# Rescheduling of DMA stores, loads and second-layer weight preparation across three phases of a two-layer graph attention and aggregation kernel

A Trainium2 kernel in raw Bass, reviewed for correctness before it was run.

## The reference

~~~python
import numpy as np
import jax
import jax.numpy as jnp
def _softmax(x, axis=-1):
    return jax.nn.softmax(x, axis=axis)
def _gelu(x):
    return jax.nn.gelu(x, approximate=True)
def _silu(x):
    return jax.nn.silu(x)
def _sigmoid(x):
    return jax.nn.sigmoid(x)
def _layernorm(x, axis=-1, eps=1e-05):
    m = jnp.mean(x, axis=axis, keepdims=True)
    v = jnp.var(x, axis=axis, keepdims=True)
    return (x - m) / jnp.sqrt(v + eps)
def _scatter_add(tgt, idx, src, axis=0):
    return tgt.at[idx].add(src)
def _segment_sum(src, seg, n):
    return jax.ops.segment_sum(src, seg, n)
kernel_name = 'mk_adj_resnorm_d2_adj_r2_97ec63'
def setup_inputs(seed: int=0):
    np.random.seed(seed)
    _w = jnp.asarray
    def _rec_inputs():
        import jax
        import jax.numpy as jnp
        _gk = jax.random.key(seed)
        x = 7.22e-05 + 1 * jax.random.normal(jax.random.fold_in(_gk, 1), (4096, 512), jnp.float32)
        _w = (1.0 + jnp.arange(4096, dtype=jnp.float32)) ** (-0.5)
        _w = _w / _w.mean()
        _pij = jnp.clip(0.000488281 * _w[:, None] * _w[None, :], 0.0, 1.0)
        _a = jax.random.uniform(jax.random.fold_in(_gk, 2), (4096, 4096)) < _pij
        _af = _a.astype(jnp.float32)
        adj = _af
        return (x, adj)
    x, adj = _rec_inputs()
    def _L0_gnn_setup():
        import jax, jax.numpy as jnp
        import numpy as np
        N = 4096
        D = 512
        key = jax.random.key(seed)
        ks = jax.random.split(key, 13)
        w_scale = 1.0 / np.sqrt(D)
        inp = {'query': jax.random.normal(ks[0], (N, D), dtype=jnp.float32), 'key': jax.random.normal(ks[1], (N, D), dtype=jnp.float32), 'value': jax.random.normal(ks[2], (N, D), dtype=jnp.float32), 'adj_matrix': jax.random.randint(ks[3], (N, N), 0, 2).astype(jnp.float32), 'Wq': jax.random.normal(ks[4], (D, D), dtype=jnp.float32) * w_scale, 'bq': jax.random.normal(ks[5], (D,), dtype=jnp.float32) * 0.01, 'Wk': jax.random.normal(ks[6], (D, D), dtype=jnp.float32) * w_scale, 'bk': jax.random.normal(ks[7], (D,), dtype=jnp.float32) * 0.01, 'Wv': jax.random.normal(ks[8], (D, D), dtype=jnp.float32) * w_scale, 'bv': jax.random.normal(ks[9], (D,), dtype=jnp.float32) * 0.01, 'Wm': jax.random.normal(ks[10], (D, D), dtype=jnp.float32) * w_scale, 'bm': jax.random.normal(ks[11], (D,), dtype=jnp.float32) * 0.01}
        return inp
    _L0_gnn_all = _L0_gnn_setup()
    _L0_gnn_in = {k: v for k, v in _L0_gnn_all.items() if k in ('key', 'value', 'Wq', 'bq', 'Wk', 'bk', 'Wv', 'bv', 'Wm', 'bm')}
    del _L0_gnn_all
    def _L1_gnn_setup():
        import jax, jax.numpy as jnp
        import numpy as np
        N = 4096
        D_IN = 512
        D_OUT = 512
        key = jax.random.key(seed)
        k1, k2, k3, k4 = jax.random.split(key, 4)
        features = jax.random.normal(k1, (N, D_IN), dtype=jnp.float32)
        adj = jax.random.uniform(k2, (N, N), dtype=jnp.float32)
        W = jax.random.normal(k3, (D_OUT, D_IN), dtype=jnp.float32) * (1.0 / np.sqrt(D_IN))
        b = jax.random.normal(k4, (D_OUT,), dtype=jnp.float32) * 0.01
        return {'features': features, 'adj': adj, 'W': W, 'b': b}
    _L1_gnn_all = _L1_gnn_setup()
    _L1_gnn_in = {k: v for k, v in _L1_gnn_all.items() if k in ('W', 'b')}
    del _L1_gnn_all
    return {'x': x, 'adj': adj, 'L0_gnn_key': _L0_gnn_in['key'], 'L0_gnn_value': _L0_gnn_in['value'], 'L0_gnn_Wq': _L0_gnn_in['Wq'], 'L0_gnn_bq': _L0_gnn_in['bq'], 'L0_gnn_Wk': _L0_gnn_in['Wk'], 'L0_gnn_bk': _L0_gnn_in['bk'], 'L0_gnn_Wv': _L0_gnn_in['Wv'], 'L0_gnn_bv': _L0_gnn_in['bv'], 'L0_gnn_Wm': _L0_gnn_in['Wm'], 'L0_gnn_bm': _L0_gnn_in['bm'], 'L1_gnn_W': _L1_gnn_in['W'], 'L1_gnn_b': _L1_gnn_in['b']}
def reference(x, adj, L0_gnn_key, L0_gnn_value, L0_gnn_Wq, L0_gnn_bq, L0_gnn_Wk, L0_gnn_bk, L0_gnn_Wv, L0_gnn_bv, L0_gnn_Wm, L0_gnn_bm, L1_gnn_W, L1_gnn_b):
    import jax
    import jax.numpy as jnp
    def _L0_gnn_ref(query, key, value, adj_matrix, Wq, bq, Wk, bk, Wv, bv, Wm, bm):
        import jax, jax.numpy as jnp
        import numpy as np
        N = 4096
        D = 512
        q = query @ Wq.T + bq
        k = key @ Wk.T + bk
        v = value @ Wv.T + bv
        scale = q.shape[0] ** 0.5
        scores = jnp.einsum('nd,md->nm', q, k) / scale
        adj_scores = scores * adj_matrix
        adj_scores = jnp.where(jnp.abs(adj_scores) < 1e-05, -1000000000.0, adj_scores)
        prob = jax.nn.softmax(adj_scores, axis=-1)
        x = jnp.einsum('nm,md->nd', prob, v)
        return x @ Wm.T + bm
    def _L1_gnn_ref(features, adj, W, b):
        import jax, jax.numpy as jnp
        import numpy as np
        N = 4096
        D_IN = 512
        D_OUT = 512
        agg = adj @ features
        out = jnp.einsum('nd,od->no', agg, W) + b
        return jax.nn.relu(out)
    x = _layernorm(x + _L0_gnn_ref(x, L0_gnn_key, L0_gnn_value, adj, L0_gnn_Wq, L0_gnn_bq, L0_gnn_Wk, L0_gnn_bk, L0_gnn_Wv, L0_gnn_bv, L0_gnn_Wm, L0_gnn_bm), axis=-1)
    x = _layernorm(x + _L1_gnn_ref(x, adj, L1_gnn_W, L1_gnn_b), axis=-1)
    return x
_drawn_inputs = setup_inputs
def setup_inputs(seed=0):
    import zlib
    import numpy as np
    out = dict(_drawn_inputs(seed))
    spreads = {}
    factors = {'L0_gnn_bq': 59.846,
     'L0_gnn_bk': 64.0,
     'L0_gnn_bv': 4.564,
     'L0_gnn_bm': 4.379,
     'L1_gnn_b': 8.0}
    for name, (base, spread) in spreads.items():
        noise = np.random.default_rng([zlib.crc32(name.encode()), seed]).standard_normal(out[name].shape)
        drawn = base * np.exp(spread * noise) if base else spread * noise
        out[name] = jnp.asarray(drawn.astype(out[name].dtype))
    for name, factor in factors.items():
        out[name] = (out[name] * factor).astype(out[name].dtype)
    return out
~~~

## The kernel before

This version passed the check below.

Parts that the change does not touch are left out, as marked.

~~~python
import concourse.bass as bass
from concourse import mybir
from contextlib import ExitStack
fp32 = mybir.dt.float32
f32r = mybir.dt.float32r
fp16 = mybir.dt.float16
bf16 = mybir.dt.bfloat16
ALU = mybir.AluOpType
ACT = mybir.ActivationFunctionType
AX = mybir.AxisListType
HI, LO = 0, 1
PASSES = ((HI, HI), (LO, HI), (HI, LO))
def wait(eng, sem, value):
    if not isinstance(value, int) or value > 0:
        eng.wait_ge(sem, value)
def attention_then_aggregation(nc, x, adj, key, value, wq, bq, wk, bk, wv, bv, wm, bm, w1, b1, out):
    N, D = x.shape
    P = 128
    KD = D // P
    NT = N // P
    HALF = N // 2
    MT = HALF // P
    C = 512
    MC = HALF // C
    TC = C // P
    SCALE = 1.0 / float(N) ** 0.5
    EPS_SCORE = 1e-5
    MASKED = -1e9
    EPS_LN = 1e-5
    ctx = ExitStack()
    def sb(scope, name, shape, dt):
        return scope.enter_context(nc.sbuf_tensor(name, shape, dt))
    def sem(name):
        return ctx.enter_context(nc.semaphore(name))
    t_dram = nc.dram_tensor("t_dram", [NT, P, 2 * D], fp32).ap()
    kt_dram = nc.dram_tensor("kt_dram", [P, 2, KD, HALF], fp32).ap()
    vp_dram = nc.dram_tensor("vp_dram", [P, 2, MT, D], fp32).ap()
    o_dram = nc.dram_tensor("o_dram", [N, D], fp32).ap()
    adj_bf = nc.dram_tensor("adj_bf", [N, N], bf16).ap()
    z_dram = nc.dram_tensor("z_dram", [N, D], fp32).ap()
    with ctx:
        ps = ctx.enter_context(nc.psum_tensor("ps", [P, 8, C], fp32))
# ... lines 43 to 49 left out
        KT = sb(resident, "KT", [P, 2, KD, HALF], f32r)
        VP = sb(resident, "VP", [P, 2, MT, D], f32r)
# ... lines 52 to 74 left out
        with nc.Block() as block:
# ... lines 76 to 132 left out
            def _(act):
# ... lines 134 to 139 left out
                for d in range(KD):
                    act.wait_ge(s_amm, d + 1)
                    nc.scalar.activation(Aq[:, HI, d, :], ps[:, d, :], ACT.Copy, scale=SCALE).then_inc(s_ahi, 1)
                act.wait_ge(s_rmm, 3)
                for e in range(KD):
                    act.wait_ge(s_wmt, e + 1)
                    nc.scalar.activation(wb[:, e, :], ps[:, e, :], ACT.Copy).then_inc(s_wmc, 1)
                for d in range(KD):
                    act.wait_ge(s_vmm, d + 1)
                    nc.scalar.activation(Wvm[:, HI, d, :], ps[:, 4 + d, :], ACT.Copy).then_inc(s_vhi, 1)
            @block.vector
            def _(dve):
                for d in range(KD):
                    dve.wait_ge(s_ahi, d + 1)
                    nc.vector.scalar_tensor_tensor(out=Aq[:, LO, d, :], in0=ps[:, d, :], scalar=SCALE,
                                                   in1=Aq[:, HI, d, :].bitcast(fp32), op0=ALU.mult,
                                                   op1=ALU.subtract).then_inc(s_alo, 1)
                dve.wait_ge(s_rmm, 3)
                nc.vector.tensor_scalar(bq_k[:, :], ps[:, 4, :], SCALE, None, ALU.mult).then_inc(s_rout, 1)
                nc.vector.tensor_scalar(bk_q[:, :], ps[:, 5, :], SCALE, None, ALU.mult).then_inc(s_rout, 1)
                nc.vector.tensor_scalar(bqbk[:, :], ps[:, 6, 0:1], SCALE, None, ALU.mult).then_inc(s_rout, 1)
                for d in range(KD):
                    dve.wait_ge(s_vhi, d + 1)
                    nc.vector.tensor_tensor(Wvm[:, LO, d, :], ps[:, 4 + d, :], Wvm[:, HI, d, :].bitcast(fp32),
                                            ALU.subtract).then_inc(s_vlo, 1)
                dve.wait_ge(s_bmm, 1)
                dve.wait_ge(s_bm, 16)
# ... lines 167 to 186 left out
        BA, BB, BC = 0, 2, 4
# ... lines 188 to 199 left out
        with nc.Block() as block:
            @block.sync
            def _(sp):
                def kv_loads(i, section):
                    half = (1 - section) * HALF
                    for b in range(2):
                        g = section * MT + 2 * i + b
                        wait(sp, k_tr, g - 1)
                        sp.dma_start(rows_a[:, b, :], key[bass.ds(half + (2 * i + b) * P, P), :]).then_inc(a_in[b], 16)
                        wait(sp, v_tr, g - 1)
                        sp.dma_start(rows_b[:, b, :], value[bass.ds(half + (2 * i + b) * P, P), :]).then_inc(b_in[b], 16)
                def x_loads(i):
                    for b in range(2):
                        g = 2 * i + b
                        wait(sp, x_tr, g - 1)
                        wait(sp, c_sum, g - 1)
                        sp.dma_start(rows_a[:, b, :], x[bass.ds(g * P, P), :]).then_inc(a_in[b], 16)
                kv_loads(0, 0)
                with sp.Fori(1, MT // 2) as i:
                    kv_loads(i, 0)
                sp.wait_ge(k_tr, MT)
                x_loads(0)
                per = NT // 2 // MC
                for c in range(MC):
                    with sp.Fori(max(per * c, 1), per * (c + 1)) as i:
                        x_loads(i)
                    sp.wait_ge(vp_lo, TC * (c + 1))
                    sp.dma_start(vp_dram[:, :, c * TC:(c + 1) * TC, :],
                                 VP[:, :, c * TC:(c + 1) * TC, :].bitcast(fp32)).then_inc(vp_st, 16)
                sp.wait_ge(x_tr, NT)
                sp.wait_ge(c_sum, NT)
                kv_loads(0, 1)
                with sp.Fori(1, MT // 2) as i:
                    kv_loads(i, 1)
            @block.tensor
            def _(pe):
                def kv_project(g, b):
                    pe.wait_ge(vt_lo, g + 1)
                    wait(pe, vp_lo, g - 1)
                    project(BC + b, b, Wvm).then_inc(v_mm, 1)
                def kv_step(i, section, first):
                    for b in range(2):
                        g = section * MT + 2 * i + b
                        pe.wait_ge(a_in[b], 16 * (section * (MT // 2 + NT // 2) + i + 1))
                        wait(pe, k_lo, g - 1)
                        transposes(BA + b, rows_a, b).then_inc(k_tr, 1)
                        pe.wait_ge(b_in[b], 16 * (section * MT // 2 + i + 1))
                        wait(pe, vt_lo, g - 1)
                        transposes(BB + b, rows_b, b).then_inc(v_tr, 1)
                        if not (first and b == 0):
# ... lines 250 to 256 left out
                def x_step(g, b, i):
                    if i is not None:
                        pe.wait_ge(a_in[b], 16 * (MT // 2 + i + 1))
                        wait(pe, xt_lo, g - 1)
                        transposes(BA + b, rows_a, b).then_inc(x_tr, 1)
                    if not isinstance(g, int) or 1 <= g <= NT:
                        pe.wait_ge(xt_lo, g)
                        wait(pe, t_add, g - 2)
                        project(BC + 1 - b, 1 - b, Aq).then_inc(t_mm, 1)
                    if not isinstance(g, int) or g >= 2:
                        pe.wait_ge(t_add, g - 1)
                        wait(pe, t_lo, g - 3)
                        transposes(BB + b, t_full, b).then_inc(t_tr, 1)
                pe.wait_ge(s_ident, 2)
                kv(0)
                pe.wait_ge(k_lo, MT)
                pe.wait_ge(vp_lo, MT)
                for i in range(2):
                    for b in range(2):
# ... lines 276 to 286 left out
            def _(act):
                def kv_value_out(g, tile, b):
                    act.wait_ge(v_mm, g + 1)
                    nc.scalar.activation(VP[:, HI, tile, :], ps[:, BC + b, :], ACT.Copy).then_inc(vp_hi, 1)
                def kv_step(i, section, first):
                    for b in range(2):
# ... lines 293 to 295 left out
                        nc.scalar.activation(KT[:, HI, :, bass.ts(tile, P)],
                                             ps[:, BA + b, :].rearrange("p (k n) -> p k n", n=P),
                                             ACT.Copy).then_inc(k_hi, 1)
                        act.wait_ge(v_tr, g + 1)
                        wait(act, v_mm, g - 1)
                        nc.scalar.activation(srcT[:, b, HI, :], ps[:, BB + b, :], ACT.Copy).then_inc(vt_hi, 1)
                        if not (first and b == 0):
                            kv_value_out(g - 1, tile - 1, 1 - b)
# ... lines 304 to 309 left out
                def x_step(g, b, inside):
                    if inside:
                        act.wait_ge(x_tr, g + 1)
                        wait(act, t_mm, g - 1)
                        nc.scalar.activation(srcT[:, b, HI, :], ps[:, BA + b, :], ACT.Copy).then_inc(xt_hi, 1)
                    if not isinstance(g, int) or g >= 2:
                        act.wait_ge(t_tr, g - 1)
                        return True
                    return False
                kv(0)
                act.wait_ge(v_mm, MT)
                for b in range(2):
                    x_step(b, b, True)
                for b in range(2):
                    x_step(2 + b, b, True)
                    nc.scalar.activation(t_split[:, b, 0:D], ps[:, BB + b, :], ACT.Copy).then_inc(t_hi, 1)
                with act.Fori(2, NT // 2) as i:
                    for b in range(2):
                        x_step(2 * i + b, b, True)
                        act.wait_ge(t_st[b], 16 * (i - 1))
                        nc.scalar.activation(t_split[:, b, 0:D], ps[:, BB + b, :], ACT.Copy).then_inc(t_hi, 1)
                for b in range(2):
                    x_step(NT + b, b, False)
                    act.wait_ge(t_st[b], 16 * (NT // 2 - 1))
                    nc.scalar.activation(t_split[:, b, 0:D], ps[:, BB + b, :], ACT.Copy).then_inc(t_hi, 1)
                act.wait_ge(kt_st, 32 * MC)
                act.wait_ge(vp_st, 16 * MC)
                kv(1)
            @block.vector
            def _(dve):
                def kv_value_out(g, tile, b):
                    dve.wait_ge(vp_hi, g + 1)
                    nc.vector.tensor_tensor(VP[:, LO, tile, :], ps[:, BC + b, :], VP[:, HI, tile, :].bitcast(fp32),
                                            ALU.subtract).then_inc(vp_lo, 1)
                def kv_step(i, section, first):
                    for b in range(2):
                        tile = 2 * i + b
                        g = section * MT + tile
                        dve.wait_ge(k_hi, g + 1)
                        nc.vector.tensor_tensor(KT[:, LO, :, bass.ts(tile, P)],
                                                ps[:, BA + b, :].rearrange("p (k n) -> p k n", n=P),
                                                KT[:, HI, :, bass.ts(tile, P)].bitcast(fp32),
                                                ALU.subtract).then_inc(k_lo, 1)
                        dve.wait_ge(vt_hi, g + 1)
                        nc.vector.tensor_tensor(srcT[:, b, LO, :], ps[:, BB + b, :], srcT[:, b, HI, :].bitcast(fp32),
                                                ALU.subtract).then_inc(vt_lo, 1)
                        if not (first and b == 0):
                            kv_value_out(g - 1, tile - 1, 1 - b)
# ... lines 358 to 363 left out
                def x_step(g, b, i):
                    if i is not None:
                        dve.wait_ge(xt_hi, g + 1)
                        nc.vector.tensor_tensor(srcT[:, b, LO, :], ps[:, BA + b, :], srcT[:, b, HI, :].bitcast(fp32),
                                                ALU.subtract).then_inc(xt_lo, 1)
                        wait(dve, c_out, g - 1)
                        nc.vector.tensor_tensor_reduce(out=xu[:, :], in0=rows_a[:, b, :], in1=bk_q[:, :], scale=1.0,
                                                       scalar=bqbk[:, 0:1], op0=ALU.mult, op1=ALU.add,
                                                       accum_out=c_tmp[:, b:b + 1]).then_inc(c_sum, 1)
                    if not isinstance(g, int) or 1 <= g <= NT:
                        dve.wait_ge(t_mm, g)
                        wait(dve, t_tr, g - 2)
                        nc.vector.tensor_tensor(t_full[:, 1 - b, :], ps[:, BC + 1 - b, :], bq_k[:, :],
                                                ALU.add).then_inc(t_add, 1)
                    if i is not None:
                        dve.wait_ge(c_sum, g + 1)
                        nc.vector.tensor_copy(c_all[:, bass.ds(g, 1)], c_tmp[:, b:b + 1]).then_inc(c_out, 1)
                    if not isinstance(g, int) or g >= 2:
                        dve.wait_ge(t_hi, g - 1)
                        nc.vector.tensor_tensor(t_split[:, b, D:2 * D], ps[:, BB + b, :],
                                                t_split[:, b, 0:D].bitcast(fp32), ALU.subtract).then_inc(t_lo, 1)
                kv(0)
                for i in range(2):
                    for b in range(2):
                        x_step(2 * i + b, b, i)
                with dve.Fori(2, NT // 2) as i:
                    for b in range(2):
                        x_step(2 * i + b, b, i)
                for b in range(2):
                    x_step(NT + b, b, None)
                kv(1)
            @block.gpsimd
            def _(pool):
                for c in range(MC):
                    pool.wait_ge(k_lo, TC * (c + 1))
                    for s in (HI, LO):
                        pool.dma_start(kt_dram[:, s, :, c * C:(c + 1) * C],
                                       KT[:, s, :, c * C:(c + 1) * C].bitcast(fp32)).then_inc(kt_st, 16)
                with pool.Fori(0, NT // 2) as i:
                    for b in range(2):
                        pool.wait_ge(t_lo, 2 * i + b + 1)
                        pool.dma_start(t_dram[2 * i + b, :, :], t_split[:, b, :].bitcast(fp32)).then_inc(t_st[b], 16)
                for b in range(2):
                    pool.wait_ge(t_st[b], 16 * (NT // 2))
        work.close()
        prep.close()
        work = ExitStack()
        adj_rows = sb(work, "adj_rows", [P, 2, HALF], fp32)
        prob = sb(work, "prob", [P, 2, HALF], fp32)
        small = sb(work, "small", [P, 2, C], fp32)
# ... lines 414 to 438 left out
        s_max, s_exp, s_keep, s_c = sem("s_max"), sem("s_exp"), sem("s_keep"), sem("s_c")
        p_use, s_mv = sem("p_use"), sem("s_mv")
        p_tr, p_hi, p_lo, o_mm = [sem(n) for n in ("p_tr", "p_hi", "p_lo", "o_mm")]
        ab_st = [sem("ab_st%d" % b) for b in range(2)]
        o_out = sem("o_out")
        o_st = [sem("o_st%d" % b) for b in range(2)]
        m_step, m_w, xb = sem("m_step"), sem("m_w"), sem("xb")
        BS, BP, BO = 0, 4, 6
        with nc.Block() as block:
            @block.sync
            def _(sp):
                def loads(g, n, b, half):
                    if not isinstance(g, int) or g >= 2:
                        sp.wait_ge(ab_st[b], 8 * (g - b))
                    sp.dma_start(adj_rows[:, b, :], adj[bass.ds(n * P, P), half * HALF:(half + 1) * HALF])\
                      .then_inc(adj_in[b], 16)
                    wait(sp, s_mm, MC * (g - 1))
                    sp.dma_start(t_in[:, b, :, :].rearrange("p s d -> p (s d)").bitcast(fp32), t_dram[n, :, :])\
                      .then_inc(q_in[b], 16)
                def loads_x_o(n, b):
                    sp.dma_start(x_in[:, b, :], x[bass.ds(n * P, P), :]).then_inc(xo_in[b], 16)
                    sp.dma_start(o_in[:, b, :], o_dram[bass.ds(n * P, P), :]).then_inc(xo_in[b], 16)
                def store(g, n, b, half):
                    sp.wait_ge(o_out, g + 1)
                    dst = z_dram if half == 1 else o_dram
                    sp.dma_start(dst[bass.ds(n * P, P), :], z_out[:, b, :]).then_inc(o_st[b], 16)
                for n in range(3):
                    loads(n, n, n % 2, 0)
                with sp.Fori(1, NT // 2 - 1) as i:
                    for b in range(2):
                        loads(2 * i + b + 1, 2 * i + b + 1, 1 - b, 0)
                        store(2 * i + b - 2, 2 * i + b - 2, b, 0)
                loads(NT - 1, NT - 1, 1, 0)
                for n in (NT - 4, NT - 3):
                    store(n, n, n % 2, 0)
                sp.wait_ge(s_mm, MC * NT)
                for c in range(MC):
                    sp.dma_start(KT[:, :, :, c * C:(c + 1) * C].rearrange("p s k n -> p (s k) n").bitcast(fp32),
                                 kt_dram[:, :, :, c * C:(c + 1) * C].rearrange("p s k n -> p (s k) n"))\
                      .then_inc(kt_in[c], 16)
                loads(NT, 0, 0, 1)
                store(NT - 2, NT - 2, 0, 0)
                loads(NT + 1, 1, 1, 1)
                sp.wait_ge(o_mm, NT)
                for c in range(MC):
                    sp.dma_start(VP[:, :, c * TC:(c + 1) * TC, :].bitcast(fp32),
                                 vp_dram[:, :, c * TC:(c + 1) * TC, :]).then_inc(vp_in[c], 16)
                store(NT - 1, NT - 1, 1, 0)
                for b in range(2):
                    sp.wait_ge(o_st[b], 16 * (NT // 2))
                for b in range(2):
                    loads_x_o(b, b)
                loads(NT + 2, 2, 0, 1)
                with sp.Fori(1, NT // 2 - 1) as i:
                    for b in range(2):
                        loads(NT + 2 * i + b + 1, 2 * i + b + 1, 1 - b, 1)
                        store(NT + 2 * i + b - 2, 2 * i + b - 2, b, 1)
                        loads_x_o(2 * i + b, b)
                loads(2 * NT - 1, NT - 1, 1, 1)
                for n in (NT - 4, NT - 3):
                    store(NT + n, n, n % 2, 1)
                    loads_x_o(n + 2, n % 2)
                for b in range(2):
                    store(2 * NT - 2 + b, NT - 2 + b, b, 1)
                for b in range(2):
                    sp.wait_ge(o_st[b], 16 * NT)
            @block.gpsimd
            def _(pool):
                for half in range(2):
                    with pool.Fori(0, NT // 2) as i:
                        for b in range(2):
                            pool.wait_ge(s_adj, MC * (half * NT + 2 * i + b + 1))
                            pool.dma_start(adj_bf[bass.ds((2 * i + b) * P, P), half * HALF:(half + 1) * HALF],
                                           adj_rows[:, b, :]).then_inc(ab_st[b], 16)
                for b in range(2):
                    pool.wait_ge(ab_st[b], 16 * NT)
            @block.tensor
            def _(pe):
                def scores(g, b, c):
                    wait(pe, s_adj, MC * (g - 1) + c + 1)
                    n = 0
                    for s, m in PASSES:
                        for k in range(KD):
# ... lines 522 to 524 left out
                            n += 1
                    last.then_inc(s_mm, 1)
                def turn(g, b, r):
                    if r == 0:
                        pe.wait_ge(s_exp, g + 1)
                    wait(pe, p_lo, MC * g + r - 1)
                    for j in range(TC):
                        m = r * TC + j
# ... lines 533 to 535 left out
                def weigh(g, b, r):
                    if r == 0:
                        wait(pe, o_out, g - 1)
                    pe.wait_ge(p_lo, MC * g + r + 1)
                    for j in range(TC):
# ... lines 541 to 545 left out
                def step(g, b, i, half, make, use):
                    if make:
                        pe.wait_ge(q_in[b], 16 * (half * NT // 2 + i + 1))
                    for c in range(MC):
                        if make:
# ... lines 551 to 573 left out
            def _(act):
                def magnitude(g, b, c):
                    act.wait_ge(s_adj, MC * g + c + 1)
                    wait(act, s_mask, MC * g + c - 1)
                    nc.scalar.activation(small[:, c % 2, :], prob[:, b, c * C:(c + 1) * C], ACT.Abs).then_inc(s_abs, 1)
                def exponentials(g, b):
                    act.wait_ge(s_max, g + 1)
                    wait(act, s_keep, g - 1)
                    nc.scalar.activation(prob[:, b, :], prob[:, b, :], ACT.Exp, bias=nmax[:, b:b + 1],
                                         accum_out=rsum[:, b:b + 1]).then_inc(s_exp, 1)
                def turned(g, r):
                    act.wait_ge(p_tr, MC * g + r + 1)
                    slot_free(g, r)
                    nc.scalar.activation(probT[:, r % 2, HI, :], ps[:, BP + r % 2, :], ACT.Copy).then_inc(p_hi, 1)
                def slot_free(g, r):
                    if r >= 2:
# ... lines 590 to 762 left out
        WT = sb(work, "WT", [P, 2, KD, D], f32r)
# ... lines 764 to 769 left out
        QUARTER = N // 4
        QT = QUARTER // P
        adjT = sb(work, "adjT", [P, 4, QT, C], bf16)
        G = sb(work, "G", [P, 2, KD, C], f32r)
# ... lines 774 to 789 left out
        f_mm, f_out = sem("f_mm"), sem("f_out")
        zf_in = [sem("zf_in%d" % b) for b in range(2)]
        f_x1, f_sum, f_bn = sem("f_x1"), sem("f_sum"), sem("f_bn")
        f_var, f_std, f_res = sem("f_var"), sem("f_std"), sem("f_res")
        f_mv, f_rstd = sem("f_mv"), sem("f_rstd")
        out_st = [sem("out_st%d" % b) for b in range(2)]
        BG, BF = 0, 6
        NB = N // C
        FIRST_F, NEXT_F = 2, 3
        with nc.Block() as block:
            @block.sync
            def _(sp):
                sp.dma_start(w_raw[:, :, :], w1.rearrange("(o p) e -> p o e", p=P)).then_inc(w_in, 16)
                sp.dma_start(b1_rep[:, :], b1.rearrange("(a n) -> a n", a=1).to_broadcast([P, D])).then_inc(b1_in, 16)
                def z_group(i, b):
                    wait(sp, x1_lo, TC * (2 * i + b - 1))
                    sp.dma_start(z_in[:, b, :, :],
                                 z_dram[bass.ds((2 * i + b) * C, C), :].rearrange("(k p) d -> p k d", p=P))\
                      .then_inc(zg_in[b], 16)
                def adj_quarter(nb, q):
                    sp.dma_start_transpose(adjT[:, q, :, :], adj_bf[bass.ds(nb * C, C), q * QUARTER:(q + 1) * QUARTER])\
                      .then_inc(aq_in[q], 16)
                for i in range(NB // 2):
                    for b in range(2):
                        z_group(i, b)
                    adj_quarter(0, i)
                with sp.Fori(1, NB) as nb:
                    for q in range(4):
                        if q < 3:
                            sp.wait_ge(a_use, 3 * (nb - 1) + q + 1)
                        else:
                            sp.wait_ge(g_mm, KD * nb)
                        adj_quarter(nb, q)
            @block.tensor
            def _(pe):
                pe.wait_ge(w_in, 16)
                for e in range(KD):
                    for o in range(KD):
                        last = nc.tensor.transpose(ps[:, e, o * P:(o + 1) * P], w_raw[:, o, e * P:(e + 1) * P], ident[:, :])
                    last.then_inc(w_tr, 1)
                def aggregate(nb, m):
                    q = m // QT
                    if m % QT == 0:
                        pe.wait_ge(aq_in[q], 16 * (nb + 1))
                    for d in range(KD):
                        if m == 0:
                            wait(pe, g_lo, KD * (nb - 1) + d + 1)
                        for s in (HI, LO):
                            last = nc.tensor.matmul(ps[:, BG + d, :], X1[:, s, m, d * P:(d + 1) * P], adjT[:, q, m % QT, :],
                                                    start=(m == 0 and s == HI), stop=(m == NT - 1 and s == LO))
                        if m == NT - 1:
                            last.then_inc(g_mm, 1)
                    if m % QT == QT - 1 and m < NT - 1:
                        last.then_inc(a_use, 1)
                def output(nb, k):
                    pe.wait_ge(g_lo, KD * (nb + 1))
                    wait(pe, f_out, TC * nb + max(k - 1, 0))
                    n = 0
                    for s, w in PASSES:
                        for d in range(KD):
                            last = nc.tensor.matmul(ps[:, BF + k % 2, :], G[:, s, d, k * P:(k + 1) * P], WT[:, w, d, :],
                                                    start=(n == 0), stop=(n == 3 * KD - 1))
                            n += 1
                    last.then_inc(f_mm, 1)
                def rows(nb, outputs):
                    for m in range(NT):
                        if outputs is None:
                            pe.wait_ge(x1_lo, m + 1)
                        aggregate(nb, m)
                        if outputs is not None and m >= FIRST_F and (m - FIRST_F) % NEXT_F == 0 \
                                and (m - FIRST_F) // NEXT_F < TC:
                            output(outputs, (m - FIRST_F) // NEXT_F)
                pe.wait_ge(w_lo, KD)
                rows(0, None)
                rows(1, 0)
                with pe.Fori(2, NB) as nb:
                    rows(nb, nb - 1)
                for k in range(TC):
                    output(NB - 1, k)
            @block.scalar
            def _(act):
                act.wait_ge(n_var, 1)
                nc.scalar.activation(std[:, :, :], std[:, :, :], ACT.Sqrt).then_inc(n_std, 1)
                for e in range(KD):
                    act.wait_ge(w_tr, e + 1)
                    nc.scalar.activation(WT[:, HI, e, :], ps[:, e, :], ACT.Copy).then_inc(w_hi, 1)
                def x1_tiles(i):
                    for b in range(2):
                        for k in range(TC):
                            n = TC * (2 * i + b) + k
                            act.wait_ge(x1_full, n + 1)
                            nc.scalar.activation(X1[:, HI, bass.ds(n, 1), :].rearrange("p a d -> p (a d)"),
                                                 z_in[:, b, k, :], ACT.Copy).then_inc(x1_hi, 1)
                with act.Fori(0, NB // 2) as i:
                    x1_tiles(i)
                def root(nb, k):
                    act.wait_ge(f_var, TC * nb + k + 1)
                    nc.scalar.activation(std2[:, k % 2:k % 2 + 1], vare[:, k % 2:k % 2 + 1], ACT.Sqrt).then_inc(f_std, 1)
                def rows(nb, outputs):
                    if outputs is not None:
                        for k in range(TC):
                            root(outputs, k)
                        act.wait_ge(f_mm, TC * (outputs + 1))
                    for d in range(KD):
                        act.wait_ge(g_mm, KD * nb + d + 1)
                        nc.scalar.activation(G[:, HI, d, :], ps[:, BG + d, :], ACT.Copy).then_inc(g_hi, 1)
                rows(0, None)
                with act.Fori(1, NB) as nb:
                    rows(nb, nb - 1)
                for k in range(TC):
                    root(NB - 1, k)
            @block.vector
            def _(dve):
                nc.vector.tensor_scalar(std[:, :, :], stats[:, :, 1:2], EPS_LN, None, ALU.add).then_inc(n_var, 1)
                dve.wait_ge(n_std, 1)
                nc.vector.reciprocal(rstd[:, :, :], std[:, :, :]).then_inc(n_rstd, 1)
                for e in range(KD):
                    dve.wait_ge(w_hi, e + 1)
                    nc.vector.tensor_tensor(WT[:, LO, e, :], ps[:, e, :], WT[:, HI, e, :].bitcast(fp32),
                                            ALU.subtract).then_inc(w_lo, 1)
                dve.wait_ge(n_rstd, 1)
                with dve.Fori(0, NB // 2) as i:
                    for b in range(2):
                        dve.wait_ge(zg_in[b], 16 * (i + 1))
                        for k in range(TC):
                            n = TC * (2 * i + b) + k
                            nc.vector.tensor_scalar(z_in[:, b, k, :], z_in[:, b, k, :], stats[:, bass.ds(n, 1), 0],
                                                    rstd[:, bass.ds(n, 1), 0], ALU.subtract, ALU.mult)\
                                     .then_inc(x1_full, 1)
                        for k in range(TC):
                            n = TC * (2 * i + b) + k
                            dve.wait_ge(x1_hi, n + 1)
                            nc.vector.tensor_tensor(X1[:, LO, bass.ds(n, 1), :].rearrange("p a d -> p (a d)"),
                                                    z_in[:, b, k, :],
                                                    X1[:, HI, bass.ds(n, 1), :].rearrange("p a d -> p (a d)"),
                                                    ALU.subtract).then_inc(x1_lo, 1)
                def normalised(nb, k):
                    t = TC * nb + k
                    b = k % 2
                    dve.wait_ge(zf_in[b], 16 * (2 * nb + k // 2 + 1))
                    nc.vector.tensor_scalar(zf[:, b, :], zf[:, b, :], stats[:, bass.ds(t, 1), 0],
                                            rstd[:, bass.ds(t, 1), 0], ALU.subtract, ALU.mult).then_inc(f_x1, 1)
                def second_layer(nb, k):
                    t = TC * nb + k
                    b = k % 2
                    dve.wait_ge(f_mm, t + 1)
                    nc.vector.tensor_tensor(y[:, b, :], ps[:, BF + b, :], b1_rep[:, :], ALU.add).then_inc(f_out, 1)
                    dve.wait_ge(f_x1, t + 1)
                    dve.wait_ge(f_out, t + 1)
                    nc.vector.scalar_tensor_tensor(out=y[:, b, :], in0=y[:, b, :], scalar=0.0, in1=zf[:, b, :],
                                                   op0=ALU.max, op1=ALU.add).then_inc(f_sum, 1)
                    dve.wait_ge(f_sum, t + 1)
                    nc.vector.bn_stats(bst2[:, b, :], y[:, b, :]).then_inc(f_bn, 1)
                    dve.wait_ge(f_bn, t + 1)
                def variance(nb, k):
# ... lines 945 to 947 left out
                    dve.wait_ge(f_mv, t + 1)
                    nc.vector.tensor_scalar(vare[:, b:b + 1], mv2[:, b, 1:2], EPS_LN, None, ALU.add).then_inc(f_var, 1)
                def result(nb, k):
                    t = TC * nb + k
# ... lines 952 to 954 left out
                    dve.wait_ge(f_rstd, t + 1)
                    wait(dve, out_st[b], 16 * (2 * nb + k // 2))
                    nc.vector.tensor_scalar(res[:, b, :], y[:, b, :], mv2[:, b, 0:1], rstd2[:, b:b + 1],
                                            ALU.subtract, ALU.mult).then_inc(f_res, 1)
                def outputs(nb):
                    normalised(nb, 0)
# ... lines 961 to 970 left out
                def g_split(nb):
                    for d in range(KD):
                        dve.wait_ge(g_hi, KD * nb + d + 1)
                        nc.vector.tensor_tensor(G[:, LO, d, :], ps[:, BG + d, :], G[:, HI, d, :].bitcast(fp32),
                                                ALU.subtract).then_inc(g_lo, 1)
                dve.wait_ge(b1_in, 16)
                g_split(0)
                outputs(0)
# ... lines 979 to 983 left out
            @block.gpsimd
            def _(pool):
                def z_load(t, b):
                    pool.dma_start(zf[:, b, :], z_dram[bass.ds(t * P, P), :]).then_inc(zf_in[b], 16)
                def store(t, b):
                    pool.wait_ge(f_res, t + 1)
                    pool.dma_start(out[bass.ds(t * P, P), :], res[:, b, :]).then_inc(out_st[b], 16)
                for b in range(2):
                    z_load(b, b)
# ... lines 993 to 998 left out
                for b in range(2):
                    pool.wait_ge(out_st[b], 16 * (NT // 2))
        work.close()
_INS = ["x", "adj", "L0_gnn_key", "L0_gnn_value", "L0_gnn_Wq", "L0_gnn_bq", "L0_gnn_Wk", "L0_gnn_bk", "L0_gnn_Wv",
        "L0_gnn_bv", "L0_gnn_Wm", "L0_gnn_bm", "L1_gnn_W", "L1_gnn_b"]
def kernel(**inputs):
# ... lines 1005 to 1009 left out
    for name in _INS:
        a = _np.ascontiguousarray(inputs[name])
        arrays["in_" + name] = a
        args.append(nc.dram_tensor("in_" + name, a.shape, mybir.dt.from_np(a.dtype), kind="ExternalInput").ap())
    args.append(nc.dram_tensor("out_0", (4096, 512), fp32, kind="ExternalOutput").ap())
# ... lines 1015 to 1018 left out
~~~

## The change

The change hides more DMA time behind compute without altering any arithmetic. In preparation, the projected keys and values of the second half go to DRAM in smaller pieces, the value tiles one per trip between the x loads. In attention, each score operand is requested before its adjacency rows, key chunks are reloaded as soon as the last scores over each chunk finish, and one load is moved up between the value chunks. In the final phase, aggregation starts without waiting for the second layer's weights, which are transposed into PSUM banks 4 to 7 after the first eight row tiles.

~~~diff
--- before.py
+++ after.py
@@ -218,15 +218,14 @@
                 with sp.Fori(1, MT // 2) as i:
                     kv_loads(i, 0)
                 sp.wait_ge(k_tr, MT)
                 x_loads(0)
-                per = NT // 2 // MC
-                for c in range(MC):
-                    with sp.Fori(max(per * c, 1), per * (c + 1)) as i:
-                        x_loads(i)
-                    sp.wait_ge(vp_lo, TC * (c + 1))
-                    sp.dma_start(vp_dram[:, :, c * TC:(c + 1) * TC, :],
-                                 VP[:, :, c * TC:(c + 1) * TC, :].bitcast(fp32)).then_inc(vp_st, 16)
+                sp.wait_ge(vp_lo, MT)
+                with sp.Fori(1, NT // 2) as i:
+                    sp.dma_start(vp_dram[:, :, bass.ds(i - 1, 1), :],
+                                 VP[:, :, bass.ds(i - 1, 1), :].bitcast(fp32)).then_inc(vp_st, 16)
+                    x_loads(i)
+                sp.dma_start(vp_dram[:, :, MT - 1, :], VP[:, :, MT - 1, :].bitcast(fp32)).then_inc(vp_st, 16)
                 sp.wait_ge(x_tr, NT)
                 sp.wait_ge(c_sum, NT)
                 kv_loads(0, 1)
                 with sp.Fori(1, MT // 2) as i:
@@ -331,10 +330,10 @@
                 for b in range(2):
                     x_step(NT + b, b, False)
                     act.wait_ge(t_st[b], 16 * (NT // 2 - 1))
                     nc.scalar.activation(t_split[:, b, 0:D], ps[:, BB + b, :], ACT.Copy).then_inc(t_hi, 1)
-                act.wait_ge(kt_st, 32 * MC)
-                act.wait_ge(vp_st, 16 * MC)
+                act.wait_ge(kt_st, 16 * 2 * KD * MC)
+                act.wait_ge(vp_st, 16 * MT)
                 kv(1)
             @block.vector
             def _(dve):
                 def kv_value_out(g, tile, b):
@@ -396,10 +395,11 @@
             def _(pool):
                 for c in range(MC):
                     pool.wait_ge(k_lo, TC * (c + 1))
                     for s in (HI, LO):
-                        pool.dma_start(kt_dram[:, s, :, c * C:(c + 1) * C],
-                                       KT[:, s, :, c * C:(c + 1) * C].bitcast(fp32)).then_inc(kt_st, 16)
+                        for k in range(KD):
+                            pool.dma_start(kt_dram[:, s, k, c * C:(c + 1) * C],
+                                           KT[:, s, k, c * C:(c + 1) * C].bitcast(fp32)).then_inc(kt_st, 16)
                 with pool.Fori(0, NT // 2) as i:
                     for b in range(2):
                         pool.wait_ge(t_lo, 2 * i + b + 1)
                         pool.dma_start(t_dram[2 * i + b, :, :], t_split[:, b, :].bitcast(fp32)).then_inc(t_st[b], 16)
@@ -447,15 +447,15 @@
         with nc.Block() as block:
             @block.sync
             def _(sp):
                 def loads(g, n, b, half):
+                    wait(sp, s_mm, MC * (g - 1))
+                    sp.dma_start(t_in[:, b, :, :].rearrange("p s d -> p (s d)").bitcast(fp32), t_dram[n, :, :])\
+                      .then_inc(q_in[b], 16)
                     if not isinstance(g, int) or g >= 2:
                         sp.wait_ge(ab_st[b], 8 * (g - b))
                     sp.dma_start(adj_rows[:, b, :], adj[bass.ds(n * P, P), half * HALF:(half + 1) * HALF])\
                       .then_inc(adj_in[b], 16)
-                    wait(sp, s_mm, MC * (g - 1))
-                    sp.dma_start(t_in[:, b, :, :].rearrange("p s d -> p (s d)").bitcast(fp32), t_dram[n, :, :])\
-                      .then_inc(q_in[b], 16)
                 def loads_x_o(n, b):
                     sp.dma_start(x_in[:, b, :], x[bass.ds(n * P, P), :]).then_inc(xo_in[b], 16)
                     sp.dma_start(o_in[:, b, :], o_dram[bass.ds(n * P, P), :]).then_inc(xo_in[b], 16)
                 def store(g, n, b, half):
@@ -470,26 +470,27 @@
                         store(2 * i + b - 2, 2 * i + b - 2, b, 0)
                 loads(NT - 1, NT - 1, 1, 0)
                 for n in (NT - 4, NT - 3):
                     store(n, n, n % 2, 0)
-                sp.wait_ge(s_mm, MC * NT)
                 for c in range(MC):
+                    sp.wait_ge(s_mm, MC * (NT - 1) + c + 1)
                     sp.dma_start(KT[:, :, :, c * C:(c + 1) * C].rearrange("p s k n -> p (s k) n").bitcast(fp32),
                                  kt_dram[:, :, :, c * C:(c + 1) * C].rearrange("p s k n -> p (s k) n"))\
                       .then_inc(kt_in[c], 16)
                 loads(NT, 0, 0, 1)
                 store(NT - 2, NT - 2, 0, 0)
                 loads(NT + 1, 1, 1, 1)
                 sp.wait_ge(o_mm, NT)
                 for c in range(MC):
+                    if c == 2:
+                        loads(NT + 2, 2, 0, 1)
                     sp.dma_start(VP[:, :, c * TC:(c + 1) * TC, :].bitcast(fp32),
                                  vp_dram[:, :, c * TC:(c + 1) * TC, :]).then_inc(vp_in[c], 16)
                 store(NT - 1, NT - 1, 1, 0)
                 for b in range(2):
                     sp.wait_ge(o_st[b], 16 * (NT // 2))
                 for b in range(2):
                     loads_x_o(b, b)
-                loads(NT + 2, 2, 0, 1)
                 with sp.Fori(1, NT // 2 - 1) as i:
                     for b in range(2):
                         loads(NT + 2 * i + b + 1, 2 * i + b + 1, 1 - b, 1)
                         store(NT + 2 * i + b - 2, 2 * i + b - 2, b, 1)
@@ -798,10 +799,8 @@
         FIRST_F, NEXT_F = 2, 3
         with nc.Block() as block:
             @block.sync
             def _(sp):
-                sp.dma_start(w_raw[:, :, :], w1.rearrange("(o p) e -> p o e", p=P)).then_inc(w_in, 16)
-                sp.dma_start(b1_rep[:, :], b1.rearrange("(a n) -> a n", a=1).to_broadcast([P, D])).then_inc(b1_in, 16)
                 def z_group(i, b):
                     wait(sp, x1_lo, TC * (2 * i + b - 1))
                     sp.dma_start(z_in[:, b, :, :],
                                  z_dram[bass.ds((2 * i + b) * C, C), :].rearrange("(k p) d -> p k d", p=P))\
@@ -811,9 +810,13 @@
                       .then_inc(aq_in[q], 16)
                 for i in range(NB // 2):
                     for b in range(2):
                         z_group(i, b)
-                    adj_quarter(0, i)
+                        if b == 0:
+                            adj_quarter(0, i)
+                    if i == 0:
+                        sp.dma_start(w_raw[:, :, :], w1.rearrange("(o p) e -> p o e", p=P)).then_inc(w_in, 16)
+                        sp.dma_start(b1_rep[:, :], b1.rearrange("(a n) -> a n", a=1).to_broadcast([P, D])).then_inc(b1_in, 16)
                 with sp.Fori(1, NB) as nb:
                     for q in range(4):
                         if q < 3:
                             sp.wait_ge(a_use, 3 * (nb - 1) + q + 1)
@@ -821,13 +824,15 @@
                             sp.wait_ge(g_mm, KD * nb)
                         adj_quarter(nb, q)
             @block.tensor
             def _(pe):
-                pe.wait_ge(w_in, 16)
-                for e in range(KD):
-                    for o in range(KD):
-                        last = nc.tensor.transpose(ps[:, e, o * P:(o + 1) * P], w_raw[:, o, e * P:(e + 1) * P], ident[:, :])
-                    last.then_inc(w_tr, 1)
+                def second_weights():
+                    pe.wait_ge(w_in, 16)
+                    for e in range(KD):
+                        for o in range(KD):
+                            last = nc.tensor.transpose(ps[:, 4 + e, o * P:(o + 1) * P], w_raw[:, o, e * P:(e + 1) * P],
+                                                       ident[:, :])
+                        last.then_inc(w_tr, 1)
                 def aggregate(nb, m):
                     q = m // QT
                     if m % QT == 0:
                         pe.wait_ge(aq_in[q], 16 * (nb + 1))
@@ -854,14 +859,16 @@
                 def rows(nb, outputs):
                     for m in range(NT):
                         if outputs is None:
                             pe.wait_ge(x1_lo, m + 1)
+                            if m == QT:
+                                second_weights()
                         aggregate(nb, m)
                         if outputs is not None and m >= FIRST_F and (m - FIRST_F) % NEXT_F == 0 \
                                 and (m - FIRST_F) // NEXT_F < TC:
                             output(outputs, (m - FIRST_F) // NEXT_F)
+                rows(0, None)
                 pe.wait_ge(w_lo, KD)
-                rows(0, None)
                 rows(1, 0)
                 with pe.Fori(2, NB) as nb:
                     rows(nb, nb - 1)
                 for k in range(TC):
@@ -869,11 +876,8 @@
             @block.scalar
             def _(act):
                 act.wait_ge(n_var, 1)
                 nc.scalar.activation(std[:, :, :], std[:, :, :], ACT.Sqrt).then_inc(n_std, 1)
-                for e in range(KD):
-                    act.wait_ge(w_tr, e + 1)
-                    nc.scalar.activation(WT[:, HI, e, :], ps[:, e, :], ACT.Copy).then_inc(w_hi, 1)
                 def x1_tiles(i):
                     for b in range(2):
                         for k in range(TC):
                             n = TC * (2 * i + b) + k
@@ -881,8 +885,11 @@
                             nc.scalar.activation(X1[:, HI, bass.ds(n, 1), :].rearrange("p a d -> p (a d)"),
                                                  z_in[:, b, k, :], ACT.Copy).then_inc(x1_hi, 1)
                 with act.Fori(0, NB // 2) as i:
                     x1_tiles(i)
+                for e in range(KD):
+                    act.wait_ge(w_tr, e + 1)
+                    nc.scalar.activation(WT[:, HI, e, :], ps[:, 4 + e, :], ACT.Copy).then_inc(w_hi, 1)
                 def root(nb, k):
                     act.wait_ge(f_var, TC * nb + k + 1)
                     nc.scalar.activation(std2[:, k % 2:k % 2 + 1], vare[:, k % 2:k % 2 + 1], ACT.Sqrt).then_inc(f_std, 1)
                 def rows(nb, outputs):
@@ -902,12 +909,8 @@
             def _(dve):
                 nc.vector.tensor_scalar(std[:, :, :], stats[:, :, 1:2], EPS_LN, None, ALU.add).then_inc(n_var, 1)
                 dve.wait_ge(n_std, 1)
                 nc.vector.reciprocal(rstd[:, :, :], std[:, :, :]).then_inc(n_rstd, 1)
-                for e in range(KD):
-                    dve.wait_ge(w_hi, e + 1)
-                    nc.vector.tensor_tensor(WT[:, LO, e, :], ps[:, e, :], WT[:, HI, e, :].bitcast(fp32),
-                                            ALU.subtract).then_inc(w_lo, 1)
                 dve.wait_ge(n_rstd, 1)
                 with dve.Fori(0, NB // 2) as i:
                     for b in range(2):
                         dve.wait_ge(zg_in[b], 16 * (i + 1))
@@ -922,8 +925,12 @@
                             nc.vector.tensor_tensor(X1[:, LO, bass.ds(n, 1), :].rearrange("p a d -> p (a d)"),
                                                     z_in[:, b, k, :],
                                                     X1[:, HI, bass.ds(n, 1), :].rearrange("p a d -> p (a d)"),
                                                     ALU.subtract).then_inc(x1_lo, 1)
+                for e in range(KD):
+                    dve.wait_ge(w_hi, e + 1)
+                    nc.vector.tensor_tensor(WT[:, LO, e, :], ps[:, 4 + e, :], WT[:, HI, e, :].bitcast(fp32),
+                                            ALU.subtract).then_inc(w_lo, 1)
                 def normalised(nb, k):
                     t = TC * nb + k
                     b = k % 2
                     dve.wait_ge(zf_in[b], 16 * (2 * nb + k // 2 + 1))
~~~

## The check

The check is the build for the chip, then a run in the instruction-level simulator with its race detector on. The run must end, and the outputs must be finite and agree with the reference within bounds. The ways it can end:

A. it passes
B. a data race: two accesses to the same memory (SBUF, PSUM or DRAM) that nothing orders, a PSUM bank conflict among them
C. a semaphore race: a wait that different increments can meet, or an increment or clear that is not ordered with a wait and can change what the wait sees
D. deadlock or hang: instructions wait on each other for ever, whether the build finds the cycle, the simulator stops, or the run times out
E. NaN or inf turns up in an output or on the way
F. wrong values: finite, but they differ from the reference by more than the check allows
G. a read of memory that was never written or still holds another tile's data, or an access out of bounds
H. the build refuses the kernel: no space, an operand or instruction that the hardware rules do not allow, or a check of the builder such as low-precision accumulation
I. the chip stops the program with an error

## The review, before the run

Sizes: NT=32, MT=16, KD=MC=TC=4, QT=8, NB=8.

**VP store.** SP now waits `vp_lo, MT` before any store, so all 16 tiles have both their HI and LO parts. That wait cannot block on x work. `kv(0)` produces all 16 increments, and PE already waits for the same count before its x steps. `Fori(1, NT // 2)` stores tiles 0 to 14 and the static store adds tile 15. That is 16 DMAs and 256 increments, matching `act.wait_ge(vp_st, 16 * MT)`. VP is next written in `kv(1)`: ACT follows this wait, and DVE's LO write follows `vp_hi`. The store has a loop-dependent SBUF address, the first visible DMA here that does. The slice keeps dim 0 as partitions and stays within the row, so a legality failure is only a small doubt.

**KT store.** There are MC·2·KD = 32 DMAs, or 512 increments, matching `16 * 2 * KD * MC`. `k_lo` at `TC * (c + 1)` still guards each chunk. Other semaphores already reach 512.

**`loads` reorder.** `t_in[b]` was last read by scores(g-2), and `s_mm >= MC*(g-1)` covers it. `adj_rows[b]` still waits for `ab_st[b]`. The adjacency DMA now also sits behind the `s_mm` wait, but `ab_st` for g-2 already implies `s_adj` for g-2, and hence scores(g-2). No new cycle arises.

**KT reload.** `s_mm >= MC*(NT-1)+c+1` is the completion of scores(31, c), the last reader of that 512-column chunk if scores index KT by `c`, as the chunked `kt_in[c]` indicates. PE issues scores in order, so the count identifies the chunk.

**`loads(NT + 2, 2, 0, 1)` between VP chunks.** This place deserves the least trust, because SP now holds back VP chunks 2 and 3, store(31) and the first `loads_x_o`. It waits for `s_mm >= 132`, which is scores(32), and `ab_st[0] >= 272`, the 17th store on that buffer, which needs `s_adj >= 132`. Scores(32) need KT and `t_in`, both issued earlier. The product for tile 32 needs `adj_rows[0]`, issued by `loads(NT, 0, 0, 1)`. VP chunks 2 and 3 are needed by weigh(32), which comes after exponentials(32) and therefore after `s_adj` for 32. The output of tile 31 needs the z_out slot of tile 29, whose store was issued earlier. A hidden DVE or ACT wait on `xo_in[0]` before the products of tile 32 would close a cycle. Those inputs belong to the merge after weigh(32), so this is unlikely.

**Final block, PSUM.** `aggregate(0, m)` accumulates in banks 0 to 3 while `second_weights` writes banks 4 to 7, so no open accumulation group is cleared. Output reuses banks 6 and 7 only after `pe.wait_ge(w_lo, KD)`. DVE's LO subtraction follows `w_hi`, so both readers are finished by then. Rows(0) does not read WT.

**Final block, order.** PE issues the transposes at m=8, needing only `x1_lo >= 9` and `w_in`. The DVE and ACT X1 loops need no PE result. ACT then drains `w_tr`, DVE drains `w_hi`, and both reach the G split. PE finishes rows(0) without `w_lo`, so there is no circular wait. SP issues w1 and b1 after z groups 0 and 1, neither of which waits. `adj_quarter(0, i)` before `z_group(i, 1)` writes a separate buffer. The old code already loaded `w_raw` alongside z_in and adjT, so they do not alias. The four X1 groups per parity still match `zg_in`.

**Values.** The operands, dtypes, pass order and start/stop flags are unchanged. No buffer gains a read before its write.

Chances: A 87%, B 3%, C 1%, D 4%, E 0.5%, F 1%, G 0.5%, H 2.5%, I 0.5%.

Forecast: A

## The result

The version passed the check.

## Which parts matter

Each of these was run through the same check:

- the change without its part at lines 222 to 336 (from `per = NT // 2 // MC`) of the kernel before: passed the check
- the change without its part at lines 400 to 457 (from `pool.dma_start(kt_dram[:, s, :, c * C:(c + 1) * C],`) of the kernel before: deadlocked ("DeadlockException: Deadlock detected! / simulate(): machine quiescent with 16 timeline(s) still parked — deadlock: /   core 0 I-1031: parked on SemWait { wait: SyncWait { sync_type: semaphore, id: 136, ant_name: Some("kt_st"), wait_mode: sem_ge_imm, wait_value: Some(512), wait_reg: None }, receive_overhead_ns: 4 }")

## Why

The run that passed covers the whole change. The reasons below come from counting the printed lines.

**`kt_st`.** This is the count that a left-out run tests. Pool issues MC·2·KD = 4·2·4 = 32 DMAs of 16, so 512 increments, and ACT waits `act.wait_ge(kt_st, 16 * 2 * KD * MC)`, also 512. The full total leaves no doubt about which DMAs have landed.

Without the part at lines 400 to 457, Pool keeps 4·2 = 8 DMAs, which is 128, while ACT still waits for 512. In code order, ACT reaches that wait after its last `x_step` and before `kv(1)`. The only printed increments of `kt_st` are Pool's KT stores, which come before its `t_dram` loop. Once they are done no increment is left, and the simulator reported the wait parked at 512. Leaving that part out also restores the old order inside `loads`, but the stall is in the earlier block, so the run says nothing about that reorder.

**The weaker wait that also passed.** Without the part at lines 222 to 336, the wait returns to `act.wait_ge(kt_st, 32 * MC)`, 128, against 512 increments. It passed, so the check does not need the full count. A likely reason is that ACT has by then waited for `t_st[b]` up to 240, on stores that Pool issues after every KT store. No run shows whether the detector relied on that.

**`vp_st`.** The trips i = 1 to 15 store tiles 0 to 14 and the static store adds tile 15. That is 16 DMAs, 256 increments, equal to `16 * MT`. `sp.wait_ge(vp_lo, MT)` puts both halves of every tile before the first store. Leaving the old wait of `16 * MC` = 64 beside the new stores would leave the wait below the full 256 (not run).

**`loads`.** For tile g the adjacency load waits on `ab_st[b]`, which follows the products of tile g-2 and hence its scores. The `s_mm` wait now ahead of it therefore adds no new dependency. `loads(NT + 2, 2, 0, 1)` waits for `s_mm` 132 and `ab_st[0]` 272, both from tile 32, whose inputs SP requested earlier. Part of `step` is left out above, so the absence of a cycle rests on the passing run.

**PSUM in the last block.** `aggregate` holds open sums in banks 0 to 3 when the transposes run at `if m == QT:`. They write `ps[:, 4 + e, ...]`, banks 4 to 7. Keeping the old `ps[:, e, ...]` would overwrite those sums (not run). `output` reuses banks 6 and 7 only after `pe.wait_ge(w_lo, KD)`, and `w_lo` follows `w_hi`, so both readers are done.

**Loop order in the last block.** ACT and DVE now take the weights after their X1 loops. Suppose ACT's `w_tr` loop had stayed first. ACT would wait for transposes that PE issues only at m = 8; PE would first wait at m = 0 for `x1_lo`; DVE's `x1_lo` would wait for `x1_hi`, which ACT increments after the `w_tr` loop. That is a cycle (not run). With the loops moved, X1 needs nothing from PE.

No left-out run separates the `loads` reorder, the early `loads(NT + 2, ...)` or the last block from the rest, and neither run shows whether the change is faster.

## On a chip

The simulator pass does not show how the DMA queues behave in time on silicon, but each `kt_st` and `vp_st` wait is for the full total, which by the Trainium skill's DMA page is the only value that means all data has landed. The same page says that a transpose next to ordinary DMAs needs nothing, which covers loading `w_raw` beside the `adjT` transposes. Nothing shown tests the VP store's loop-dependent SBUF address on a chip, or the speed.

## The review in hindsight

The forecast of A was right. The steps that decided it were the two store counts, "There are MC·2·KD = 32 DMAs, or 512 increments" and "16 DMAs and 256 increments", together with the last-block argument that "The DVE and ACT X1 loops need no PE result." The first count agrees with the full run, which got past the wait for 512, and with the left-out run, which stalled on that wait with only the old eight stores.

The review spent most of its doubt on `loads(NT + 2, 2, 0, 1)` and argued it from the values 132 and 272. The full run ended, which agrees with it.

One small gap: "needing only `x1_lo >= 9` and `w_in`" omits that PE has already waited on `aq_in[0]` at m = 0. That wait is harmless, because SP issues `adj_quarter(0, 0)` after `z_group(0, 0)`, which does not wait.

## What to carry to other kernels

When a DMA is split into smaller ones, recount its semaphore and change every wait with it: 8 DMAs against a wait for 512 left an engine parked for ever. A wait left too low may still pass, as 128 against 512 did here, so a pass does not prove a wait sufficient; count it. When weight preparation moves into the middle of an accumulation on trn2, give it other PSUM banks, because a first matmul clears the bits of its whole bank over the quadrants it writes.
